# A change to a kernel

A Trainium2 kernel in Tile. Each change is traced through the code before it is run; then its result is given, and at the end why.

## The inputs

From the reference program:

~~~python
kernel_name = 'mk_gnn_resnorm_d4_gnn_r8_44db38'
~~~

The reference program's inputs, by name, type and shape:

~~~text
x: float32 [6250, 128]
src: int32 [100000]
dst: int32 [100000]
edge_attr_128: float32 [100000, 128]
edge_type_3: int32 [100000]
edge_weight: float32 [100000]
L0_gnn_u: float32 [64, 128]
L0_gnn_W0: float32 [128, 384]
L0_gnn_b0: float32 [128]
L0_gnn_W1: float32 [128, 128]
L0_gnn_b1: float32 [128]
L0_gnn_W2: float32 [128, 128]
L0_gnn_b2: float32 [128]
L0_gnn_g0: float32 [128]
L0_gnn_bt0: float32 [128]
L0_gnn_g1: float32 [128]
L0_gnn_bt1: float32 [128]
L0_gnn_g2: float32 [128]
L0_gnn_bt2: float32 [128]
L1_gnn_W: float32 [128, 128]
L1_gnn_b: float32 [128]
L2_gnn_Wmsg: float32 [3, 256, 128]
L2_gnn_bmsg: float32 [3, 128]
L2_gnn_Wupd: float32 [256, 128]
L2_gnn_bupd: float32 [128]
L2_gnn_gamma: float32 [128]
L2_gnn_beta: float32 [128]
L3_gnn_W: float32 [128, 128]
L3_gnn_b: float32 [128]
L3_gnn_gamma: float32 [128]
L3_gnn_beta: float32 [128]
~~~

## The kernel

This version passes the check below. Parts that the changes do not touch are left out, as marked.

~~~python
import math
from contextlib import ExitStack
import concourse.bass as bass
import concourse.tile as tile
from concourse import mybir
from concourse._compat import with_exitstack
from concourse.masks import make_identity
F32 = mybir.dt.float32
F16 = mybir.dt.float16
BF16 = mybir.dt.bfloat16
I32 = mybir.dt.int32
AF = mybir.ActivationFunctionType
OP = mybir.AluOpType
AX = mybir.AxisListType
N, E, D = 6250, 100000, 128
NW = 49
NP = NW * 128
NB = 13
CH = E // 128
ET = E - CH * 128
UN = 11
# ... lines 22 to 28 stand in the diff
TW = 640.0
SX = 1024.0
SY = 256.0
SWT = 4096.0
def quant(q, sg):
    q = min(max(q, 0.0), 1.0)
    return N * q * q + sg * 2.0 * N * q * math.sqrt(q * (1.0 - q) / E)
def window(c0, c1, sg=6.0, pad=3):
    lo = int(math.floor(quant(128.0 * c0 / E, -sg))) - pad
    hi = int(math.ceil(quant(128.0 * c1 / E, sg))) + pad + 1
    return max(lo, 0), min(hi, NP)
WIN = [window(c, c + 1) for c in range(NCH)]
WINB = [window(CB * b, CB * b + CB, 5.0) for b in range(NBD)]
def cols(bands, k):
    return min(512, WINB[bands - 1][1] - 512 * k)
def blocks(bands):
    return (WINB[bands - 1][1] + 511) // 512
def pairs(bands, k):
    hi = WINB[bands - 1][1]
    r = []
    for b in range(bands):
        x0, x1 = max(WINB[b][0], 512 * k), min(WINB[b][1], 512 * k + 512, hi)
# ... lines 51 to 56 stand in the diff
    return 128 * (r + 1) <= n - 4.5 * math.sqrt(n)
def ready_band(ratio, r):
    for b in range(NBD):
        if need(E / N * 128.0 * ratio * (b + 1) / NBD, r):
            return b
    return NBD - 1
LEVB = [ready_band(1.0, r) for r in range(NLEV)]
# ... lines 64 to 67 left out
class Gnn:
# ... lines 69 to 72 left out
    def setup(self):
        nc, tc, a = self.nc, self.tc, self.a
        c = self.const
        self.ident = c.tile([128, 128], F32, name="ident")
# ... lines 77 to 79 left out
        ws = ExitStack()
        wt = ws.enter_context(tc.tile_pool(name="wtmp", bufs=1))
        def load(name, src, shape, pool=c):
# ... lines 83 to 91 left out
        w0 = load("w0", a["L0_gnn_W0"], [128, 384], wt)
        w1 = load("w1", a["L0_gnn_W1"], [128, 128], wt)
        w2 = load("w2", a["L0_gnn_W2"], [128, 128], wt)
# ... lines 95 to 109 left out
        with tc.tile_pool(name="wps", bufs=2, space=bass.MemoryType.PSUM) as ps:
            def tr(name, src, pool=c):
# ... lines 112 to 138 left out
            nc.scalar.copy(self.b2[0:3, :], p[0:3, :])
        ws.close()
# ... lines 141 to 147 left out
    def load_x(self, pool):
        nc, a = self.nc, self.a
        self.xn = pool.tile([128, NW, 128], F32, name="xn")
# ... lines 151 to 163 stand in the diff
        for j in range(min(4, NW - 4 * b)):
            self.nc.tensor.transpose(p[:, 128 * j:128 * j + 128],
                                     col[:, 4 * b + j:4 * b + j + 1].to_broadcast([128, 128]), self.ident)
    def bn_fold(self, wk, h, g, bt):
        nc = self.nc
        s = wk.tile([128, NB, 6], F32, name="bns")
        for b in range(NB):
            nc.vector.bn_stats(s[:, b, :], h[:, 512 * b:min(N, 512 * b + 512)])
        mv = wk.tile([128, 2], F32, name="bnm")
        nc.vector.bn_aggr(mv, s)
        sc = wk.tile([128, 2], F32, name="bnc")
        nc.vector.tensor_scalar(sc[:, 0:1], mv[:, 1:2], EPS, None, op0=OP.add)
        nc.scalar.activation(sc[:, 0:1], sc[:, 0:1], AF.Sqrt)
        nc.vector.reciprocal(sc[:, 0:1], sc[:, 0:1])
        nc.vector.tensor_mul(sc[:, 0:1], sc[:, 0:1], g)
# ... lines 179 to 195 left out
    def rows_ap(self, d, b, k):
        return d[512 * b:512 * b + 128 * k].rearrange("(j p) d -> p j d", p=128)
    def stats_block(self, wk, b):
# ... lines 199 to 208 left out
        nc.vector.tensor_scalar(m[:, 0, :k], st[:, :, 6], 0.0, None, op0=OP.is_gt)
        nc.vector.tensor_scalar(m[:, 1, :k], m[:, 0, :k], -1.0, 1.0, op0=OP.mult, op1=OP.add)
# ... lines 211 to 215 left out
        nc.vector.tensor_scalar(st[:, :, 8], st[:, :, 5], 1.0 / SX, None, op0=OP.mult)
        nc.vector.tensor_scalar(st[:, :, 9], st[:, :, 5], 1.0 / SY, None, op0=OP.mult)
    def node_l0(self, vt, done, h=None):
        nc, tc = self.nc, self.tc
        with tc.tile_pool(name="n0p", bufs=2, space=bass.MemoryType.PSUM) as ps, tc.tile_pool(name="n0w", bufs=2) as wk, \
                tc.tile_pool(name="n0h", bufs=1) as hp:
# ... lines 222 to 228 stand in the diff
                nc.tensor.matmul(p[:, :w], self.w0a, xt[:, :w], start=True, stop=False)
                nc.tensor.matmul(p[:, :w], self.w0b, vt(ps, wk, b), start=False, stop=True)
# ... lines 231 to 237 stand in the diff
                bi = wk.tile([128, 1], F32, name="n0bi")
                nc.vector.tensor_add(bi, p[:, 0:1], self.l0b[l + 1])
                for b in range(NB):
# ... lines 241 to 243 left out
                    nc.tensor.matmul(p[:, :w], ws, h[:, s], start=True, stop=True)
                    nc.scalar.activation(h[:, s], p[:, :w], AF.Relu, bias=bi)
            sc = self.bn_fold(wk, h, self.l0g[2], self.l0t[2])
# ... lines 247 to 257 stand in the diff
            p = ps.tile([128, 4, 128], F32, name="fbp")
            for j in range(k):
                n0 = 512 * b + 128 * j
                nc.tensor.matmul(p[:, j, :], h[:, n0:n0 + 128], dg, start=True, stop=False)
                nc.tensor.matmul(p[:, j, :], self.ones, tr, start=False, stop=True)
            y = wk.tile([128, 4, 128], F32, name="fby")
            nc.vector.tensor_add(y[:, 0:k], p[:, 0:k], self.xn[:, 4 * b:4 * b + k, :])
            self.ln(wk, self.xn[:, 4 * b:4 * b + k, :], y, k)
            done(ps, wk, b, k)
    def node_l1(self, ps, wk, b, agg, sc):
# ... lines 268 to 275 left out
        with tc.issue_after(last.ins):
            xt = self.transpose_block(ps, wk, b)
# ... lines 278 to 286 left out
    def node_l2(self, ps, wk, b, agg, sc):
# ... lines 288 to 295 left out
        with tc.issue_after(last.ins):
            xt = self.transpose_block(ps, wk, b)
# ... lines 298 to 337 left out
    def finish_l3(self, h):
        nc, tc = self.nc, self.tc
        with tc.tile_pool(name="f3p", bufs=2, space=bass.MemoryType.PSUM) as ps, tc.tile_pool(name="f3w", bufs=2) as wk:
            sc = self.bn_fold(wk, h, self.l3g, self.l3t)
# ... lines 342 to 357 left out
    def front(self, sc):
        nc, tc, a, c = self.nc, self.tc, self.a, self.fc
        ident = self.ident
        self.idh = sc.tile([128, 128], F16, name="idh")
        nc.vector.tensor_copy(self.idh, ident)
        pi = c.tile([128, 3], I32, name="pi")
        nc.gpsimd.iota(pi[:, 0:1], pattern=[[0, 1]], base=0, channel_multiplier=1)
        nc.vector.tensor_scalar(pi[:, 1:2], pi[:, 0:1], 4, None, op0=OP.arith_shift_right)
        nc.vector.tensor_scalar(pi[:, 2:3], pi[:, 0:1], 15, None, op0=OP.bitwise_and)
        pf = c.tile([128, 3], F32, name="pf")
        nc.vector.tensor_copy(pf, pi)
        nc.vector.tensor_scalar(pf[:, 1:2], pf[:, 1:2], 1.0, None, op0=OP.add)
        nc.vector.tensor_scalar(pf[:, 2:3], pf[:, 2:3], 128.0, None, op0=OP.mult)
        self.iwp = sc.tile([128, CB // 2, NW, 2], F16, name="iwp")
        nc.gpsimd.iota(self.iwp, pattern=[[0, CB // 2], [1, NW], [0, 2]], base=0, channel_multiplier=0,
# ... lines 373 to 380 stand in the diff
        nc.vector.memset(self.sel, 0.0)
        nc.vector.memset(self.sel[:, 33:34], 1.0)
        self.ones16 = c.tile([128, 1], F16, name="ones16")
        nc.vector.memset(self.ones16, 1.0)
        self.ones32 = c.tile([128, 1], F32, name="ones32")
# ... lines 386 to 395 stand in the diff
        self.base = c.tile([NW, NBD + 1], F32, name="base")
        nc.vector.memset(self.base[:, 0:1], 0.0)
        self.cntb = c.tile([NW, NBD], F32, name="cntb")
        self.thr = c.tile([NW, NBD + 1], F32, name="thr")
        nc.sync.dma_start(self.thr, a["const"][4 * NCH:4 * NCH + NW * (NBD + 1)].rearrange("(w b) -> w b", w=NW))
        self.ws = sc.tile([128, NCH], F16, name="ws")
        self.V = sc.tile([128, NCH // 2, 2, 2], F16, name="V")
        self.VD = sc.tile([128, B1 * CB // 2, 3, 2], F16, name="VD")
# ... lines 404 to 412 stand in the diff
                                           ap=[[0, 128], [NCH, 4], [1, NCH]]))
            k1i = wk.tile([128, NBD, CB], I32, name="k1i", bufs=1)
            nc.gpsimd.iota(k1i, pattern=[[0, NBD], [8, CB]], base=0, channel_multiplier=0)
            k1 = wk.tile([128, NBD * CB], F32, name="k1", bufs=1)
            nc.vector.tensor_scalar(k1, k1i.rearrange("p a b -> p (a b)"), pf[:, 1:2], None, op0=OP.add)
# ... lines 418 to 420 left out
            for g in range(8):
                r0 = 102 * g
                R = min(102, NCH - r0)
# ... lines 424 to 438 left out
                nc.vector.tensor_scalar(f[:R, 0], f[:R, 0], float(NP - 1), None, op0=OP.min)
                nc.vector.scalar_tensor_tensor(f[:R, 5], f[:R, 2], float(NP), f[:R, 0], op0=OP.mult, op1=OP.add)
                def tr(src):
                    p = ps.tile([128, 128], F32, name="sm")
                    nc.tensor.transpose(p[:, :R], src, ident[:R, :R])
                    return p[:, :R]
                def pr(x):
                    return x.rearrange("p (c i) -> p c i", i=2)
                sl = slice(r0, r0 + R)
                Vv = self.V.rearrange("p c v i -> p v c i")[:, :, r0 // 2:(r0 + R) // 2, :]
                nc.scalar.copy(self.ws[:, sl], tr(f[:R, 3, :]))
                nc.vector.tensor_scalar(Vv[:, 1], pr(tr(f[:R, 4, :])), pf[:, 2:3], None, op0=OP.add)
                nc.vector.tensor_copy(Vv[:, 0], pr(k1[:, sl]))
                nc.vector.tensor_copy(self.six[:, sl], tr(f[:R, 0, :]))
# ... lines 453 to 458 stand in the diff
                    self.check(wk, v, 0.0, OP.is_lt)
                    self.check(wk, v, win[0:n, q, r0:r0 + r1] if n == 128 else win[0:n, q, r0 + r1 - 1:r0 + r1], OP.is_ge)
                both(self.dl[:, r0:r0 + full], 1, 128, full)
                nd = min(R, B1 * CB - r0)
                if nd > 0:
                    both(db[:, :nd], 3, 128, nd)
                if g == 7:
# ... lines 466 to 483 stand in the diff
        wsv = self.ws.rearrange("p (c i) -> p c i", i=2)
        C2 = slice(17 * b, 17 * b + 17)
        oh = w.tile([128, 17, NW, 2], F16, name="oh")
        nc.vector.tensor_tensor(oh, wsv[:, C2, None, :].to_broadcast([128, 17, NW, 2]), self.iwp, op=OP.is_equal)
        T = ps.tile([128, 512], F32, name="sm")
        for cc in range(CB):
            nc.tensor.matmul(T[0:CB, 0:NW], self.sel[:, 33 - cc:67 - cc], oh[:, cc // 2, :, cc % 2],
                             start=(cc == 0), stop=(cc == CB - 1))
        Ts = w.tile([CB, NW], F16, name="Ts")
        nc.scalar.copy(Ts, T[0:CB, 0:NW])
        cp = ps.tile([128, 512], F32, name="sm")
        nc.tensor.matmul(cp[0:CB, 0:NW], self.U[0:CB, 0:CB], Ts, start=True, stop=True)
        Cs = w.tile([CB, NW], F16, name="Cs")
        nc.scalar.copy(Cs, cp[0:CB, 0:NW])
        cn = ps.tile([128, 512], F32, name="sm")
        nc.tensor.matmul(cn[0:NW, 0:1], Ts, self.ones16[0:CB], start=True, stop=True)
        nc.vector.tensor_copy(self.cntb[:, b:b + 1], cn[0:NW, 0:1])
        nc.vector.tensor_add(self.base[:, b + 1:b + 2], self.base[:, b:b + 1], self.cntb[:, b:b + 1])
        ixf = w.tile([NW, 1], F32, name="ixf")
        nc.vector.scalar_tensor_tensor(ixf, self.base[:, b:b + 1], float(LROW - 128), self.wsb, op0=OP.min, op1=OP.add)
        ix = w.tile([NW, 1], I32, name="ix")
        nc.vector.tensor_copy(ix, ixf)
        prod = w.tile([128, 17, NW, 2], F16, name="prod", bufs=1)
        for q in range(4):
            k = min(5, 17 - 5 * q)
# ... lines 509 to 531 stand in the diff
            cl = self.cell[:, b]
# ... lines 533 to 548 stand in the diff
        nc.vector.tensor_add(L[:, 0], L[:, 0], L[:, 1])
        lp = ps.tile([128, 512], F32, name="sm")
        nc.tensor.transpose(lp[0:NW, 0:128], L[:, 0], self.ident)
# ... lines 552 to 555 left out
    def load_level(self, r, w, ps):
# ... lines 557 to 562 left out
        nc.tensor.transpose(p[:, 0:NW], lf, self.ident[0:NW, 0:NW])
        Li = w.tile([128, 3, NW], I32, name="lvL")
        nc.vector.tensor_copy(Li[:, 0], p[:, 0:NW])
        nc.vector.tensor_scalar(Li[:, 1], Li[:, 0], 7, None, op0=OP.arith_shift_right)
        nc.vector.tensor_scalar(Li[:, 2], Li[:, 0], 127, None, op0=OP.bitwise_and)
# ... lines 568 to 578 stand in the diff
            k = min(3, NW - t0)
            acc = ps.tile([128, 3, 130], F32, name="acc")
            first = True
# ... lines 582 to 596 stand in the diff
            if kk == 0:
                continue
            d = self.S[:, t0:t0 + kk, :]
            if gi == 0:
                nc.scalar.copy(d, acc[:, 0:kk, 0:129])
            else:
                nc.vector.tensor_add(d, d, acc[:, 0:kk, 0:129])
    def l0(self, h1, srt):
        nc, tc = self.nc, self.tc
        groups = [[0], [1], [2, 3], [4, 5, 6], list(range(7, NLEV))]
        with tc.tile_pool(name="gat", bufs=2) as w, tc.tile_pool(name="srp", bufs=2, space=bass.MemoryType.PSUM) as ps:
            sw = srt.enter_context(tc.tile_pool(name="srt", bufs=2, side="right"))
            nxt = 0
            for gi, rs in enumerate(groups):
# ... lines 611 to 615 left out
                lev = {r: self.load_level(r, w, ps) for r in rs}
# ... lines 617 to 620 left out
                if nxt == NBD and srt is not None:
                    srt.close()
                    srt = None
                    hp = h1.enter_context(tc.tile_pool(name="hl1p", bufs=1, side="right"))
                    self.hl1 = hp.tile([128, NW, 2, 128], F16, name="hl1")
                    self.z3 = self.hl1.rearrange("p a b c -> p (a b c)").bitcast(F32).rearrange("p (a c) -> p a c", c=128)
                    self.load_x(hp)
            self.check(w, self.cntb, 128.0, OP.is_gt)
            self.check(w, self.base[:, 1:NBD + 1], self.thr[:, 0:NBD], OP.is_lt)
            self.check(w, self.base[:, NBD:NBD + 1], self.thr[:, NBD:NBD + 1], OP.is_gt)
    def mlp(self):
        nc = self.nc
        rc = self.rc
        nc.vector.tensor_scalar(rc, self.S[:, :, 128], 1.0, None, op0=OP.max)
        nc.vector.reciprocal(rc, rc)
        def vt(ps, wk, b):
# ... lines 637 to 643 stand in the diff
            nc.vector.tensor_copy(t[:, 0:128 * k], p[:, 0:128 * k])
            return t[:, 0:128 * k]
        def done(ps, wk, b, k):
            self.store_hl(self.hl1, self.t1d, b, k)
        self.node_l0(vt, done, h=self.S.rearrange("p w d -> p (w d)"))
    def store_hl(self, hl, d, b, k):
        nc = self.nc
        x = self.xn[:, 4 * b:4 * b + k, :]
        t = hl[:, 4 * b:4 * b + k]
        nc.scalar.activation(t[:, :, 0, :], x, AF.Copy, scale=SX)
        nc.vector.scalar_tensor_tensor(t[:, :, 1, :], x, SX, t[:, :, 0, :], op0=OP.mult, op1=OP.subtract)
        if d is not None:
            nc.sync.dma_start(self.rows_ap(d, b, k), t.rearrange("p j h d -> p j (h d)"))
    def build(self):
        nc, tc = self.nc, self.tc
        wk, ps = self.bw, self.bp
        for k in range(blocks(B1)):
            specs = [("t", B1, F16, self.at[k])]
            if k < blocks(B2):
# ... lines 663 to 719 stand in the diff
        table = {1: self.t1d, 2: self.t2d, 3: self.t3d}[l]
        nbd = {1: B1, 2: B2, 3: B3}[l]
        c0 = CB * nbd
        kd = blocks(nbd)
        WG = 7
        with tc.tile_pool(name="lw", bufs=2) as wk, tc.tile_pool(name="lp", bufs=1, space=bass.MemoryType.PSUM) as ps:
# ... lines 726 to 731 left out
            tails = {b: [c for c in range(c0, NCH) if touch(c, b)] for b in range(NB)}
            acc, sta, dfin = {}, {}, set()
            def bank(b):
                if b not in acc:
                    if tails[b]:
                        acc[b] = ps.tile([128, 512], F32, name="lacc", bufs=2)
                        nc.tensor.matmul(acc[b], zero[:, 0:128], zero, start=True, stop=False, skip_group_check=True)
                    else:
                        acc[b] = ps.tile([128, 512], F32, name="lS0" if l == 2 else "ld", bufs=2 if l == 3 else 1)
# ... lines 741 to 760 left out
            def dense(b):
                n = cols(nbd, b)
                if l == 2:
                    S = [ps.tile([128, 512], F32, name=f"lS{v}", bufs=1) for v in range(3)]
                else:
                    A = bank(b)
                for w0 in range(0, NW, WG):
# ... lines 768 to 779 left out
                    for j in range(WG):
                        ws = w0 + j
# ... lines 782 to 795 left out
                if l == 2:
                    sv = []
                    for v in range(3):
                        sv.append(wk.tile([128, 512], F32, name="sv", bufs=3))
                        nc.scalar.activation(sv[v][:, 0:n], S[v][:, 0:n], AF.Copy, scale=SY / SX * (1.0 if v == 0 else 2.0 ** 24))
                    for v in range(3):
                        nc.tensor.matmul(bank(b)[:, 0:n], self.ms[:, v, :], sv[v][:, 0:n], start=(v == 0 and not tails[b]),
                                         stop=False, skip_group_check=True)
                dfin.add(b)
# ... lines 805 to 809 left out
            gen = (x for b in dorder for x in dense(b))
            done = 0
            def stat_bank(b):
# ... lines 813 to 821 stand in the diff
            for i, c in enumerate(range(c0, NCH)):
                lo, hi = WIN[c]
                if l < 3:
                    g = wk.tile([128, 256], F16, name="tg", bufs=12)
                else:
                    g = wk.tile([128, 128], F32, name="tg3", bufs=12)
# ... lines 828 to 835 stand in the diff
                    nc.vector.tensor_scalar(o[:, 0:hi - lo], self.iof[:, 0:hi - lo], self.dl[:, c:c + 1],
                                            self.wt[:, c:c + 1], op0=OP.is_equal, op1=OP.mult)
                    parts = [g]
                for b in range(lo // 512, (hi - 1) // 512 + 1):
                    x0, x1 = max(lo, 512 * b), min(hi, 512 * b + 512)
                    for part in parts:
# ... lines 842 to 848 stand in the diff
                    if tails[b][-1] <= c and (b >= kd or b in dfin):
                        fin.remove(b)
                        finish(b)
            for _ in gen:
# ... lines 853 to 856 left out
            self.finish_l3(h)
    def take_stats(self, ps, wk, b, sta):
# ... lines 859 to 872 stand in the diff
    def y_block(self, ps, wk, b):
        nc = self.nc
        k = min(4, NW - 4 * b)
        xt = self.transpose_block(ps, wk, b)
        for j in range(k):
            n0 = 512 * b + 128 * j
            p = ps.tile([128, 3, 128], F32, name="yps", bufs=1)
            nc.tensor.matmul(p, xt[:, 128 * j:128 * j + 128], self.m2, start=True, stop=True)
            t = wk.tile([128, 3, 2, 128], F16, name="yhl")
            nc.scalar.activation(t[:, :, 0, :], p, AF.Copy, scale=SY)
            nc.vector.scalar_tensor_tensor(t[:, :, 1, :], p, SY, t[:, :, 0, :], op0=OP.mult, op1=OP.subtract)
            nc.sync.dma_start(self.t2d.rearrange("(t n) d -> n t d", t=3)[n0:n0 + 128],
                              t.rearrange("p t h d -> p t (h d)"))
    def fast(self):
        nc, tc, dr = self.nc, self.tc, self.dram
        self.t1d = dr.tile([NP, 256], F16, name="t1d")
        self.t2d = dr.tile([3 * NP, 256], F16, name="t2d")
        self.t3d = dr.tile([NP, 128], F32, name="t3d")
        self.at = [dr.tile([128, NW, cols(B1, k)], F16, name=f"at{k}") for k in range(blocks(B1))]
        self.ae = [dr.tile([128, NW, cols(B2, k)], I32, name=f"ae{k}") for k in range(blocks(B2))]
        self.aw = [dr.tile([128, NW, cols(B3, k)], F32, name=f"aw{k}") for k in range(blocks(B3))]
        with tc.tile_pool(name="fc", bufs=1) as self.fc:
# ... lines 895 to 900 left out
            self.front(srt.enter_context(tc.tile_pool(name="sc", bufs=1, side="right")))
            h1 = ExitStack()
# ... lines 903 to 910 stand in the diff
                self.mlp()
                with tc.tile_pool(name="hsw", bufs=2) as wk, \
                        tc.tile_pool(name="hsp", bufs=1, space=bass.MemoryType.PSUM) as ps:
                    self.head_stats(ps, wk)
                self.build()
# ... lines 916 to 922 stand in the diff
            sq = wk.tile([128, 3, 128], F32, name="gdq")
            nc.scalar.activation(sq, self.m2, AF.Square)
# ... lines 925 to 931 left out
            nc.vector.tensor_scalar(v, s[:, 0:384], 300.0, None, op0=OP.is_gt)
# ... lines 933 to 941 left out
    def gen_agg(self, dst, M, seg, lhs, nper=1):
        nc, tc = self.nc, self.tc
        HB = 7
        with tc.tile_pool(name="gc", bufs=1) as gc, tc.tile_pool(name="gk", bufs=2) as gk, \
                tc.tile_pool(name="gp", bufs=1, space=bass.MemoryType.PSUM) as gp:
            zero = gc.tile([128, 512], F32, name="gz")
            nc.vector.memset(zero, 0.0)
            io = gc.tile([128, 512 * HB], F32, name="gio")
            for half in range(2):
# ... lines 951 to 953 left out
                nc.gpsimd.iota(io, pattern=[[1, 512 * HB]], base=n0, channel_multiplier=0,
                               allow_small_or_imprecise_dtypes=True)
                acc = gp.tile([128, HB, 512], F32, name="gacc")
                for b in range(nb):
                    nc.tensor.matmul(acc[:, b, :], zero[:, 0:128], zero, start=True, stop=False, skip_group_check=True)
                def body(e0, rows, per):
# ... lines 960 to 964 left out
                    for u in range(per):
                        l = get(u)
                        oh = gk.tile([128, 512 * HB], F32, name="goh")
# ... lines 968 to 995 left out
    def lhs_stats(self):
        nc, a = self.nc, self.a
        def f(gk, e0, rows, per):
            ty = self.ld(gk, "gty", a["edge_type_3"], e0, rows, per, I32)
# ... lines 1000 to 1032 left out
    def general(self):
# ... lines 1034 to 1037 left out
        with tc.tile_pool(name="gagg", bufs=1) as ga:
# ... lines 1039 to 1062 left out
            with tc.tile_pool(name="gnp", bufs=2, space=bass.MemoryType.PSUM) as ps, tc.tile_pool(name="gnw", bufs=2) as wk:
                for b in range(NB):
                    self.node_l1(ps, wk, b, blk(b), 5)
                    k = min(4, NW - 4 * b)
                    xt = self.transpose_block(ps, wk, b)
# ... lines 1068 to 1081 left out
            with tc.tile_pool(name="gnh", bufs=1) as hp:
                h = hp.tile([128, NP], F32, name="h3")
                with tc.tile_pool(name="gnp", bufs=2, space=bass.MemoryType.PSUM) as ps, tc.tile_pool(name="gnw", bufs=2) as wk:
                    for b in range(NB):
# ... lines 1086 to 1088 left out
                        for j in range(k):
                            nc.scalar.activation(z[:, j, :], self.xn[:, 4 * b + j, :], AF.Copy,
                                                 scale=self.st[:, 4 * b + j, 6:7])
                            nc.tensor.transpose(p[:, 128 * j:128 * j + 128], z[:, j, :], self.ident)
# ... lines 1093 to 1096 left out
    def rows_to_cols(self, agg, m, c0):
        nc = self.nc
        with self.tc.tile_pool(name="rtc", bufs=2, space=bass.MemoryType.PSUM) as ps:
            for w in range(NW):
                p = ps.tile([128, 512], F32, name="rc")
                nc.tensor.transpose(p[:, 0:m], agg[0:m, 128 * w:128 * w + 128], self.ident[0:m, 0:m])
                nc.vector.tensor_copy(self.st[:, w, c0:c0 + m], p[:, 0:m])
# ... lines 1104 to 1109 stand in the diff
        g.fast()
    if mode == "general":
        g.general()
    elif mode == "both":
        with tc.If(g.guard() > 0):
            g.general()
_INS = ['x', 'src', 'dst', 'edge_attr_128', 'edge_type_3', 'edge_weight', 'L0_gnn_u', 'L0_gnn_W0', 'L0_gnn_b0',
# ... lines 1117 to 1147 left out
~~~

## The check

Each version is built for the chip and then run in the instruction-level simulator with its race detector on. The run must end, and the outputs must be finite and agree with the reference within bounds. A version can fail by a data race, a semaphore race, a deadlock, NaN or inf, wrong values, a read of memory that it has not written, or a refusal by the build. The simulator fills memory that was never written with NaN and refuses most reads of bytes that still belong to an earlier tile. Tile gives a tile its slot at its first write; tiles of one tag take their slots in the order in which the code first writes them, while other ready work may be reordered; a deadlock over slots is found when the kernel is built.

## Change 1, to the kernel above

~~~diff
--- before.py
+++ after.py
@@ -22,7 +22,7 @@
 EPS = 1e-5
 NBD, CB, NCH = 23, 34, 782
 LROW = 2304
-NG = 16
+NG = 10
 NLEV = 17
 NST = 10
 B1, B2, B3 = 18, 14, 15
@@ -51,6 +51,7 @@
         if x0 < x1:
             r.append((b, x0, x1))
     return r
+RC = max(sum(x1 - x0 for _, x0, x1 in pairs(B1, k)) for k in range(blocks(B1)))
 def touch(c, b):
     return WIN[c][0] < min(512 * b + 512, NP) and WIN[c][1] > 512 * b
 def need(n, r):
@@ -151,13 +152,13 @@
         nc.vector.memset(self.xn[:, NW - 1, :], 0.0)
         nc.scalar.dma_start(self.xn[:, 0:NW - 1, :], a["x"][0:128 * (NW - 1)].rearrange("(w p) d -> p w d", p=128))
         nc.scalar.dma_start(self.xn[0:N - 128 * (NW - 1), NW - 1, :], a["x"][128 * (NW - 1):N])
-    def transpose_block(self, ps, wk, b):
+    def transpose_block(self, ps, wk, b, bufs=2):
         nc = self.nc
         k = min(4, NW - 4 * b)
         p = ps.tile([128, 512], F32, name="xtr", bufs=1)
         for j in range(k):
             nc.tensor.transpose(p[:, 128 * j:128 * j + 128], self.xn[:, 4 * b + j, :], self.ident)
-        t = wk.tile([128, 512], F32, name="xt")
+        t = wk.tile([128, 512], F32, name="xt", bufs=bufs)
         nc.scalar.copy(t[:, 0:128 * k], p[:, 0:128 * k])
         return t
     def bcast(self, p, col, b):
@@ -222,7 +223,7 @@
             if h is None:
                 h = hp.tile([128, NP], F32, name="h")
             for b in range(NB):
-                xt = self.transpose_block(ps, wk, b)
+                xt = self.transpose_block(ps, wk, b, bufs=1)
                 w = min(512, NP - 512 * b)
                 s = slice(512 * b, 512 * b + w)
                 p = ps.tile([128, 512], F32, name="n0")
@@ -231,7 +232,7 @@
                 nc.scalar.activation(h[:, s], p[:, :w], AF.Relu, bias=self.b0)
             for l in range(2):
                 sc = self.bn_fold(wk, h, self.l0g[l], self.l0t[l])
-                ws = wk.tile([128, 128], F32, name="n0ws")
+                ws = wk.tile([128, 128], F32, name="n0ws", bufs=1)
                 nc.vector.tensor_scalar(ws, self.w12[l], sc[:, 0:1], None, op0=OP.mult)
                 p = ps.tile([128, 512], F32, name="n0")
                 nc.tensor.matmul(p[:, 0:1], self.w12[l], sc[:, 1:2], start=True, stop=True)
@@ -247,11 +248,11 @@
             self.finish_bn(ps, wk, h, sc, done)
     def finish_bn(self, ps, wk, h, sc, done):
         nc = self.nc
-        dg = wk.tile([128, 128], F32, name="fbd")
+        dg = wk.tile([128, 128], F32, name="fbd", bufs=1)
         nc.vector.tensor_scalar(dg, self.ident, sc[:, 0:1], None, op0=OP.mult)
         p = ps.tile([128, 512], F32, name="fbp")
         nc.tensor.transpose(p[0:1, 0:128], sc[:, 1:2], self.ident)
-        tr = wk.tile([1, 128], F32, name="fbt")
+        tr = wk.tile([1, 128], F32, name="fbt", bufs=1)
         nc.scalar.copy(tr, p[0:1, 0:128])
         for b in range(NB):
             k = min(4, NW - 4 * b)
@@ -373,8 +374,10 @@
                        allow_small_or_imprecise_dtypes=True)
         self.io = c.tile([128, 648], F16, name="io")
         nc.gpsimd.iota(self.io, pattern=[[1, 648]], base=0, channel_multiplier=0, allow_small_or_imprecise_dtypes=True)
-        self.iof = c.tile([128, 256], F32, name="iof")
-        nc.vector.tensor_copy(self.iof, self.io[:, 0:256])
+        self.iop = c.tile([128, 648, 2], F16, name="iop")
+        nc.vector.tensor_copy(self.iop, self.io[:, :, None].to_broadcast([128, 648, 2]))
+        self.iof = c.tile([128, 176], F32, name="iof")
+        nc.vector.tensor_copy(self.iof, self.io[:, 0:176])
         self.U = sc.tile([128, 128], F16, name="U")
         nc.vector.tensor_scalar(self.U, self.io[:, 0:128], pf[:, 0:1], None, op0=OP.is_gt)
         self.sel = sc.tile([128, 67], F16, name="sel")
@@ -386,10 +389,6 @@
         nc.vector.memset(self.ones32, 1.0)
         self.zero16 = c.tile([128, 512], F16, name="zero16")
         nc.vector.memset(self.zero16, 0.0)
-        self.rsel = sc.tile([CB, CB, 128], F16, name="rsel")
-        nc.gpsimd.iota(self.rsel, pattern=[[1, CB], [0, 128]], base=0, channel_multiplier=0,
-                       allow_small_or_imprecise_dtypes=True)
-        nc.vector.tensor_scalar(self.rsel, self.rsel, pf[0:CB, 0:1], None, op0=OP.is_equal)
         self.wsb = sc.tile([NW, 1], F32, name="wsb")
         nc.vector.tensor_scalar(self.wsb, pf[0:NW, 0:1], float(LROW), None, op0=OP.mult)
         self.lst = self.dram.tile([NW * LROW, 1], I32, name="lst")
@@ -404,9 +403,9 @@
         self.six = c.tile([128, NCH], I32, name="six")
         self.yix = c.tile([128, NCH], I32, name="yix")
         self.dl = c.tile([128, NCH], F32, name="dl")
+        self.dh = c.tile([128, NCH], F16, name="dh")
         self.wt = c.tile([128, NCH], F32, name="wt")
-        self.sta = c.tile([128, NCH, 6], F16, name="sta")
-        nc.vector.memset(self.sta[:, :, 0], 1.0)
+        self.sta = c.tile([128, NCH, 5], F16, name="sta")
         with tc.tile_pool(name="fw", bufs=2) as wk, tc.tile_pool(name="fp", bufs=2, space=bass.MemoryType.PSUM) as ps:
             win = wk.tile([128, 4, NCH], F32, name="win", bufs=1)
             nc.sync.dma_start(win, bass.AP(tensor=a["const"].tensor, offset=a["const"].offset,
@@ -453,6 +452,7 @@
                 nc.vector.tensor_copy(self.yix[:, sl], tr(f[:R, 5, :]))
                 pd = tr(f[:R, 1, :])
                 nc.vector.tensor_sub(self.dl[:, sl], pd, win[:, 0, sl])
+                nc.vector.tensor_copy(self.dh[:, sl], self.dl[:, sl])
                 db = wk.tile([128, 102], F32, name="db")
                 nc.vector.tensor_sub(db[:, :R], pd, win[:, 2, sl])
                 def both(v, q, n, r1):
@@ -466,18 +466,18 @@
                     both(self.dl[0:ET, r0 + full:r0 + R], 1, ET, R)
                 ty = tr(f[:R, 2, :])
                 for q in range(3):
-                    nc.vector.tensor_scalar(self.sta[:, sl, 1 + q], ty, float(q), None, op0=OP.is_equal)
+                    nc.vector.tensor_scalar(self.sta[:, sl, q], ty, float(q), None, op0=OP.is_equal)
                 pw = tr(wf[:R, :])
                 nc.scalar.copy(self.wt[:, sl], pw)
-                nc.scalar.activation(self.sta[:, sl, 4], pw, AF.Copy, scale=SWT)
-                nc.vector.scalar_tensor_tensor(self.sta[:, sl, 5], pw, SWT, self.sta[:, sl, 4], op0=OP.mult, op1=OP.subtract)
+                nc.scalar.activation(self.sta[:, sl, 3], pw, AF.Copy, scale=SWT)
+                nc.vector.scalar_tensor_tensor(self.sta[:, sl, 4], pw, SWT, self.sta[:, sl, 3], op0=OP.mult, op1=OP.subtract)
                 if nd > 0:
                     Dv = self.VD.rearrange("p c v i -> p v c i")[:, :, r0 // 2:(r0 + nd) // 2, :]
                     nc.vector.tensor_scalar(db[:, :nd], db[:, :nd], 0.0, TW - 1.0, op0=OP.max, op1=OP.min)
                     nc.vector.scalar_tensor_tensor(Dv[:, 0], pr(ty[:, :nd]), TW, pr(db[:, :nd]), op0=OP.mult, op1=OP.add)
                     nc.vector.tensor_scalar(Dv[:, 0], Dv[:, 0], 1.0, None, op0=OP.add)
-                    nc.scalar.copy(Dv[:, 1], pr(self.sta[:, r0:r0 + nd, 4]))
-                    nc.scalar.copy(Dv[:, 2], pr(self.sta[:, r0:r0 + nd, 5]))
+                    nc.scalar.copy(Dv[:, 1], pr(self.sta[:, r0:r0 + nd, 3]))
+                    nc.scalar.copy(Dv[:, 2], pr(self.sta[:, r0:r0 + nd, 4]))
     def sort_band(self, b, w, ps):
         nc = self.nc
         NV = 5 if b < B1 else 2
@@ -509,23 +509,30 @@
             S = ps.tile([128, 5, NW, 2], F32, name="S")
             nc.tensor.matmul(S[:, 0:k], self.U, oh[:, 5 * q:5 * q + k], start=True, stop=False, skip_group_check=True)
             for j in range(2 * k):
-                nc.tensor.matmul(S[:, j // 2, :, j % 2], self.rsel[:, 10 * q + j, :], Cs, start=False,
+                nc.tensor.matmul(S[:, j // 2, :, j % 2], self.idh[0:CB, 10 * q + j:10 * q + j + 1].to_broadcast([CB, 128]), Cs, start=False,
                                  stop=(j == 2 * k - 1), skip_group_check=True)
             nc.vector.tensor_mul(prod[:, 5 * q:5 * q + k], oh[:, 5 * q:5 * q + k], S[:, 0:k])
         sp = ps.tile([128, 512], F32, name="sm")
         for j in range(NW):
             nc.tensor.matmul(sp[:, 0:CB], self.idh, prod[:, :, j, :], start=(j == 0), stop=(j == NW - 1))
-        sl = w.tile([128, CB], F32, name="sl")
-        nc.scalar.copy(sl, sp[:, 0:CB])
-        pv = w.tile([128, 17, NV, NW, 2], F16, name="pv", bufs=1)
-        for v in range(NV):
-            src = self.V[:, C2, v, None, :] if v < 2 else self.VD[:, C2, v - 2, None, :]
-            nc.vector.tensor_tensor(pv[:, :, v], oh, src.to_broadcast([128, 17, NW, 2]), op=OP.mult)
+        sl = w.tile([128, CB // 2, 2], F16, name="sl")
+        nc.scalar.copy(sl.rearrange("p a b -> p (a b)"), sp[:, 0:CB])
+        os = w.tile([128, CB // 2, 128, 2], F16, name="os", bufs=1)
+        for h0, h1 in ((0, 8), (8, 17)):
+            n = h1 - h0
+            nc.vector.tensor_tensor(os[:, h0:h1], self.iop[:, None, 0:128, :].to_broadcast([128, n, 128, 2]),
+                                    sl[:, h0:h1, None, :].to_broadcast([128, n, 128, 2]), op=OP.is_equal)
         ce = ps.tile([128, 512], F32, name="sm")
-        for cc in range(CB):
-            os = w.tile([128, 128], F16, name="os", bufs=6)
-            nc.vector.tensor_scalar(os, self.io[:, 0:128], sl[:, cc:cc + 1], None, op0=OP.is_equal)
-            nc.tensor.matmul(ce[:, 0:NV * NW], os, pv[:, cc // 2, :, :, cc % 2], start=(cc == 0), stop=(cc == CB - 1))
+        for h0, h1 in ((0, 9), (9, 17)):
+            n = h1 - h0
+            pv = w.tile([128, 9, 5, NW, 2], F16, name="pv", bufs=1)
+            for v in range(NV):
+                src = self.V[:, :, v] if v < 2 else self.VD[:, :, v - 2]
+                nc.vector.tensor_tensor(pv[:, 0:n, v], oh[:, h0:h1],
+                                        src[:, 17 * b + h0:17 * b + h1, None, :].to_broadcast([128, n, NW, 2]), op=OP.mult)
+            for cc in range(2 * h0, 2 * h1):
+                nc.tensor.matmul(ce[:, 0:NV * NW], os[:, cc // 2, :, cc % 2], pv[:, cc // 2 - h0, 0:NV, :, cc % 2],
+                                 start=(cc == 0), stop=(cc == CB - 1))
         cs = w.tile([128, NV, NW], F32, name="cs")
         nc.scalar.copy(cs.rearrange("p a b -> p (a b)"), ce[:, 0:NV * NW])
         if b < B1:
@@ -533,16 +540,18 @@
             i2 = w.tile([128, 2, NW], I32, name="i2")
             nc.vector.tensor_copy(i2[:, 0], cs[:, 1])
             nc.vector.tensor_scalar(i2[:, 1], i2[:, 0], 127, None, op0=OP.bitwise_and)
-            nc.vector.tensor_copy(cl[:, 0], i2[:, 1])
+            nc.vector.tensor_copy(cl[:, 0, 0:NW], i2[:, 1])
             gt = w.tile([128, 4, NW], F32, name="gt")
             nc.vector.tensor_scalar(gt[:, 0], cs[:, 2], TW, None, op0=OP.is_gt)
             nc.vector.tensor_scalar(gt[:, 1], cs[:, 2], 2.0 * TW, None, op0=OP.is_gt)
             nc.vector.tensor_add(gt[:, 2], gt[:, 0], gt[:, 1])
-            nc.vector.scalar_tensor_tensor(cl[:, 1], gt[:, 2], -TW, cs[:, 2], op0=OP.mult, op1=OP.add)
-            nc.vector.scalar_tensor_tensor(gt[:, 2], cs[:, 2], 0.0, gt[:, 0], op0=OP.is_gt, op1=OP.subtract)
-            nc.vector.tensor_sub(gt[:, 3], gt[:, 0], gt[:, 1])
-            nc.vector.scalar_tensor_tensor(cl[:, 2], gt[:, 3], 65536.0, gt[:, 2], op0=OP.mult, op1=OP.add)
-            nc.vector.tensor_copy(cl[:, 3:5], cs[:, 3:5])
+            nc.vector.scalar_tensor_tensor(cl[:, 1, 0:NW], gt[:, 2], -TW, cs[:, 2], op0=OP.mult, op1=OP.add)
+            if b < B2:
+                nc.vector.scalar_tensor_tensor(gt[:, 2], cs[:, 2], 0.0, gt[:, 0], op0=OP.is_gt, op1=OP.subtract)
+                nc.vector.tensor_sub(gt[:, 3], gt[:, 0], gt[:, 1])
+                nc.vector.scalar_tensor_tensor(self.celle[:, b, 0:NW], gt[:, 3], 65536.0, gt[:, 2], op0=OP.mult, op1=OP.add)
+            if b < B3:
+                nc.vector.tensor_copy(cl[:, 2:4, 0:NW], cs[:, 3:5])
         L = w.tile([128, 2, NW], F32, name="L")
         nc.vector.tensor_scalar(L[:, 0], cs[:, 0], 0.0, float(4352 * 128 * b), op0=OP.is_gt, op1=OP.mult)
         nc.vector.scalar_tensor_tensor(L[:, 1], cs[:, 0], 2048.0, cs[:, 1], op0=OP.mult, op1=OP.add)
@@ -568,11 +577,10 @@
         f = w.tile([128, 3, NW], F32, name="lvg")
         nc.vector.tensor_scalar(f[:, 0], Li[:, 1], -16.0, 0.0, op0=OP.add, op1=OP.max)
         nc.vector.tensor_scalar(f[:, 1], Li[:, 1], 0.0, 1000.0, op0=OP.is_equal, op1=OP.mult)
-        sl = w.tile([128, NW], F32, name="lvs", bufs=11)
-        nc.vector.tensor_add(sl, f[:, 1], Li[:, 2])
+        nc.vector.tensor_add(self.slv[:, :, r], f[:, 1], Li[:, 2])
         ei = w.tile([128, NW], I32, name="lve", bufs=11)
         nc.vector.tensor_copy(ei, f[:, 0])
-        return ei, sl
+        return ei
     def l0_group(self, gi, rs, lev, w, ps):
         nc, a = self.nc, self.a
         for t0 in range(0, NW, 3):
@@ -582,15 +590,21 @@
             for j in range(k):
                 ws = t0 + j
                 rr = [r for r in rs if ws < NW - 1 or r < LEV48]
+                oh = {}
+                for q in range(0, len(rr), 4):
+                    n = len(rr[q:q + 4])
+                    o = w.tile([128, 4, 128], F32, name="goh", bufs=2)
+                    nc.vector.tensor_tensor(o[:, 0:n], self.iof[:, None, 0:128].to_broadcast([128, n, 128]),
+                                            self.slv[:, ws, rr[q]:rr[q] + n, None].to_broadcast([128, n, 128]), op=OP.is_equal)
+                    for i in range(n):
+                        oh[rr[q] + i] = o[:, i]
                 for i, r in enumerate(rr):
-                    ei, sl = lev[r]
+                    ei = lev[r]
                     g = self.G[:, self.ng % NG]
                     self.ng += 1
                     nc.gpsimd.indirect_dma_start(out=g[:, 0:128], out_offset=None, in_=a["edge_attr_128"],
                                                  in_offset=bass.IndirectOffsetOnAxis(ap=ei[:, ws:ws + 1], axis=0))
-                    o = w.tile([128, 128], F32, name="goh", bufs=4)
-                    nc.vector.tensor_scalar(o, self.iof[:, 0:128], sl[:, ws:ws + 1], None, op0=OP.is_equal)
-                    nc.tensor.matmul(acc[:, j, 0:129], o, g[:, 0:129], start=first, stop=(i == len(rr) - 1),
+                    nc.tensor.matmul(acc[:, j, 0:129], oh[r], g[:, 0:129], start=first, stop=(i == len(rr) - 1),
                                      skip_group_check=True)
                     first = False
             kk = k if rs[0] < LEV48 or t0 + k < NW else k - 1
@@ -637,7 +651,7 @@
             k = min(4, NW - 4 * b)
             p = ps.tile([128, 512], F32, name="vtp", bufs=1)
             for j in range(k):
-                v = wk.tile([128, 128], F32, name="ve")
+                v = wk.tile([128, 128], F32, name="ve", bufs=1)
                 nc.vector.tensor_scalar(v, self.S[:, 4 * b + j, 0:128], rc[:, 4 * b + j:4 * b + j + 1], None, op0=OP.mult)
                 nc.tensor.transpose(p[:, 128 * j:128 * j + 128], v, self.ident)
             t = wk.tile([128, 512], F32, name="vtt", bufs=1)
@@ -663,57 +677,82 @@
                 specs.append(("e", B2, I32, self.ae[k]))
             if k < blocks(B3):
                 specs.append(("w", B3, F32, self.aw[k]))
-            stage = {}
-            for ws in range(NW):
-                par = {b: (x0, x1) for b, x0, x1 in pairs(B1, k)}
-                rhs, oh = {}, {}
-                for b, (x0, x1) in par.items():
-                    o = wk.tile([128, 512], F16, name="br", bufs=10)
-                    l0 = WINB[b][0]
-                    nc.vector.tensor_scalar(o[:, 0:x1 - x0], self.io[:, x0 - l0 + 1:x1 - l0 + 1],
-                                            self.cell[:, b, 1, ws:ws + 1], None, op0=OP.is_equal)
-                    rhs[b] = o
+            for w0 in range(0, NW, 4):
+                wn = min(4, NW - w0)
+                w2 = (wn + 1) // 2
+                par = pairs(B1, k)
+                def pv(x):
+                    return x[:, w0:w0 + 2 * w2].rearrange("p (a i) -> p a i", i=2)
+                rhs, hot = {}, {}
+                off = 0
+                r = wk.tile([128, 2, RC, 2], F16, name="br", bufs=2)
+                for b, x0, x1 in par:
+                    n, l0 = x1 - x0, WINB[b][0]
+                    rhs[b] = r[:, 0:w2, off:off + n, :]
+                    off += n
+                    nc.vector.tensor_tensor(rhs[b], self.iop[:, None, x0 - l0 + 1:x1 - l0 + 1, :].to_broadcast([128, w2, n, 2]),
+                                            pv(self.cell[:, b, 1])[:, :, None, :].to_broadcast([128, w2, n, 2]), op=OP.is_equal)
+                    hot[b] = wk.tile([128, 2, 128, 2], F16, name="bh", bufs=9)
+                    nc.vector.tensor_tensor(hot[b][:, 0:w2], self.iop[:, None, 0:128, :].to_broadcast([128, w2, 128, 2]),
+                                            pv(self.cell[:, b, 0])[:, :, None, :].to_broadcast([128, w2, 128, 2]), op=OP.is_equal)
                 for nm, nb, dt, dst in specs:
                     nco = cols(nb, k)
                     bs = pairs(nb, k)
-                    p = ps.tile([128, 512], F32, name="bA", bufs=2)
-                    todo = [(b, x0, x1, q) for b, x0, x1 in bs for q in {"t": (-1,), "e": (2,), "w": (3, 4)}[nm]]
-                    for i, (b, x0, x1, q) in enumerate(todo):
-                        l = wk.tile([128, 128], BF16 if nm == "e" else F16, name="bl" + nm, bufs=4)
-                        if q < 0:
-                            nc.vector.tensor_scalar(l, self.io[:, 0:128], self.cell[:, b, 0, ws:ws + 1], None, op0=OP.is_equal)
-                        else:
-                            nc.vector.tensor_scalar(l, self.io[:, 0:128], self.cell[:, b, 0, ws:ws + 1],
-                                                    self.cell[:, b, q, ws:ws + 1], op0=OP.is_equal, op1=OP.mult)
-                        nc.tensor.matmul(p[:, x0 - 512 * k:x1 - 512 * k], l, rhs[b][:, 0:x1 - x0], start=(i == 0),
-                                         stop=(i == len(todo) - 1), skip_group_check=True)
-                    if ws % 2 == 0:
-                        stage[nm] = wk.tile([128, 2, 512], dt, name="bs" + nm, bufs=2)
-                    nc.scalar.activation(stage[nm][:, ws % 2, 0:nco], p[:, 0:nco], AF.Copy,
-                                         scale=1.0 / SWT if nm == "w" else 1.0)
-                    if ws % 2 == 1 or ws == NW - 1:
-                        w0 = ws - ws % 2
-                        nc.sync.dma_start(dst[:, w0:ws + 1, :], stage[nm][:, 0:ws + 1 - w0, 0:nco])
+                    todo = []
+                    for b, x0, x1 in bs:
+                        for m in self.masks(nm, b):
+                            l = hot[b]
+                            if m is not None:
+                                l = wk.tile([128, 2, 128, 2], BF16 if nm == "e" else F16, name="bl" + nm,
+                                            bufs=8 if nm == "e" else 14)
+                                nc.vector.tensor_tensor(l[:, 0:w2], hot[b][:, 0:w2],
+                                                        pv(m)[:, :, None, :].to_broadcast([128, w2, 128, 2]), op=OP.mult)
+                            todo.append((b, x0, x1, l))
+                    for j in range(wn):
+                        if j % 2 == 0:
+                            stage = wk.tile([128, 2, 512], dt, name="bs" + nm, bufs=2)
+                        p = ps.tile([128, 512], F32, name="bA", bufs=2)
+                        for i, (b, x0, x1, l) in enumerate(todo):
+                            nc.tensor.matmul(p[:, x0 - 512 * k:x1 - 512 * k], l[:, j // 2, :, j % 2],
+                                             rhs[b][:, j // 2, 0:x1 - x0, j % 2], start=(i == 0),
+                                             stop=(i == len(todo) - 1), skip_group_check=True)
+                        nc.scalar.activation(stage[:, j % 2, 0:nco], p[:, 0:nco], AF.Copy,
+                                             scale=1.0 / SWT if nm == "w" else 1.0)
+                        if j % 2 == 1 or j == wn - 1:
+                            j0 = j - j % 2
+                            nc.sync.dma_start(dst[:, w0 + j0:w0 + j + 1, :], stage[:, 0:j + 1 - j0, 0:nco])
+    def masks(self, nm, b):
+        if nm == "t":
+            return [None]
+        if nm == "e":
+            return [self.celle[:, b]]
+        return [self.cell[:, b, 2], self.cell[:, b, 3]]
     def head_stats(self, ps, wk):
         nc = self.nc
         self.hblk = [b for b in range(NB) if all(c < CB * B1 for c in range(NCH) if touch(c, b))]
         for b in self.hblk:
             sta = ps.tile([128, 512], F32, name="lsta", bufs=1)
             nc.tensor.matmul(sta, self.zero16[:, 0:128], self.zero16, start=True, stop=False, skip_group_check=True)
-            for c in range(NCH):
-                if touch(c, b):
-                    self.stat_chunk(wk, sta, b, c)
+            cs = [c for c in range(NCH) if touch(c, b)]
+            for i in range(0, len(cs), 2):
+                self.stat_chunks(wk, sta, b, cs[i:i + 2])
             self.take_stats(ps, wk, b, sta)
-    def stat_chunk(self, wk, sta, b, c, o=None):
-        nc = self.nc
-        lo, hi = WIN[c]
-        x0, x1 = max(lo, 512 * b), min(hi, 512 * b + 512)
-        if o is None:
-            o = wk.tile([128, 256], F16, name="so", bufs=4)
-            nc.vector.tensor_scalar(o[:, x0 - lo:x1 - lo], self.io[:, x0 - lo:x1 - lo], self.dl[:, c:c + 1], None,
-                                    op0=OP.is_equal)
-        nc.tensor.matmul(sta[0:6, x0 - 512 * b:x1 - 512 * b], self.sta[:, c, :], o[:, x0 - lo:x1 - lo],
-                         start=False, stop=False, skip_group_check=True)
+    def hot2(self, wk, cs):
+        nc = self.nc
+        w = max(WIN[c][1] - WIN[c][0] for c in cs)
+        o = wk.tile([128, 176, 2], F16, name="o2", bufs=4)
+        n = len(cs)
+        nc.vector.tensor_tensor(o[:, 0:w, 0:n], self.iop[:, 0:w, 0:n],
+                                self.dh[:, None, cs[0]:cs[0] + n].to_broadcast([128, w, n]), op=OP.is_equal)
+        return [o[:, :, i] for i in range(n)]
+    def stat_chunks(self, wk, sta, b, cs, os=None):
+        nc = self.nc
+        for c, o in zip(cs, os or self.hot2(wk, cs)):
+            lo, hi = WIN[c]
+            x0, x1 = max(lo, 512 * b), min(hi, 512 * b + 512)
+            if x0 < x1:
+                nc.tensor.matmul(sta[0:5, x0 - 512 * b:x1 - 512 * b], self.sta[:, c, :], o[:, x0 - lo:x1 - lo],
+                                 start=False, stop=False, skip_group_check=True)
     def layer(self, l):
         nc, tc = self.nc, self.tc
         ix = self.yix if l == 2 else self.six
@@ -813,9 +852,9 @@
                 if b not in sta:
                     sta[b] = ps.tile([128, 512], F32, name="lsta", bufs=2)
                     nc.tensor.matmul(sta[b], zero[:, 0:128], zero, start=True, stop=False, skip_group_check=True)
-                    for c in range(c0):
-                        if touch(c, b):
-                            self.stat_chunk(wk, sta[b], b, c)
+                    cs = [c for c in range(c0) if touch(c, b)]
+                    for i in range(0, len(cs), 2):
+                        self.stat_chunks(wk, sta[b], b, cs[i:i + 2])
                 return sta[b]
             nt = NCH - c0
             fin = [b for b in range(NB) if tails[b]]
@@ -828,8 +867,9 @@
                 nc.gpsimd.indirect_dma_start(out=g, out_offset=None, in_=table,
                                              in_offset=bass.IndirectOffsetOnAxis(ap=ix[:, c:c + 1], axis=0))
                 if l < 3:
-                    o = wk.tile([128, 256], F16, name="to", bufs=4)
-                    nc.vector.tensor_scalar(o[:, 0:hi - lo], self.io[:, 0:hi - lo], self.dl[:, c:c + 1], None, op0=OP.is_equal)
+                    if i % 2 == 0:
+                        pair = self.hot2(wk, list(range(c, min(NCH, c + 2))))
+                    o = pair[i % 2]
                     parts = [g[:, 0:128], g[:, 128:256]]
                 else:
                     o = wk.tile([128, 256], F32, name="to3", bufs=4)
@@ -842,7 +882,7 @@
                         nc.tensor.matmul(bank(b)[:, x0 - 512 * b:x1 - 512 * b], part, o[:, x0 - lo:x1 - lo],
                                          start=False, stop=False, skip_group_check=True)
                     if l == 1 and b not in self.hblk:
-                        self.stat_chunk(wk, stat_bank(b), b, c, o)
+                        self.stat_chunks(wk, stat_bank(b), b, [c], [o])
                 while done * nt < (i + 1) * steps and next(gen, None) is None and done < steps:
                     done += 1
                 for b in list(fin):
@@ -859,14 +899,16 @@
         nc = self.nc
         k = min(4, NW - 4 * b)
         t = wk.tile([8, 512], F32, name="tst")
-        nc.scalar.copy(t[0:6], sta[0:6])
+        nc.scalar.copy(t[0:5], sta[0:5])
         p = ps.tile([128, 4, 8], F32, name="xtr", bufs=1)
         for j in range(k):
-            nc.tensor.transpose(p[:, j, 0:6], t[0:6, 128 * j:128 * j + 128], self.ident[0:6, 0:6])
+            nc.tensor.transpose(p[:, j, 0:5], t[0:5, 128 * j:128 * j + 128], self.ident[0:5, 0:5])
         s = self.st[:, 4 * b:4 * b + k]
-        nc.vector.tensor_copy(s[:, :, 0:4], p[:, 0:k, 0:4])
+        nc.vector.tensor_copy(s[:, :, 1:4], p[:, 0:k, 0:3])
+        nc.vector.tensor_add(s[:, :, 0], s[:, :, 1], s[:, :, 2])
+        nc.vector.tensor_add(s[:, :, 0], s[:, :, 0], s[:, :, 3])
         t2 = wk.tile([128, 4, 2], F32, name="tst2")
-        nc.vector.tensor_copy(t2[:, 0:k], p[:, 0:k, 4:6])
+        nc.vector.tensor_copy(t2[:, 0:k], p[:, 0:k, 3:5])
         nc.vector.tensor_add(s[:, :, 4], t2[:, 0:k, 0], t2[:, 0:k, 1])
         nc.vector.tensor_scalar(s[:, :, 4], s[:, :, 4], 1.0 / SWT, None, op0=OP.mult)
         self.stats_block(wk, b)
@@ -903,8 +945,10 @@
             with tc.tile_pool(name="l0s", bufs=1) as sp, tc.tile_pool(name="bw", bufs=2) as self.bw, \
                     tc.tile_pool(name="bp", bufs=2, space=bass.MemoryType.PSUM) as self.bp:
                 self.S = sp.tile([128, NW, 129], F32, name="S0")
-                self.cell = sp.tile([128, B1, 5, NW], F32, name="cell")
+                self.cell = sp.tile([128, B1, 4, NW + 1], F16, name="cell")
+                self.celle = sp.tile([128, B2, NW + 1], BF16, name="celle")
                 self.G = sp.tile([128, NG, 132], F32, name="G")
+                self.slv = sp.tile([128, NW, NLEV], F32, name="slv")
                 self.ng = 0
                 nc.vector.memset(self.G[:, :, 128:129], 1.0)
                 self.l0(h1, srt)
@@ -916,7 +960,15 @@
             with h1, tc.tile_pool(name="hp", bufs=1) as self.hp:
                 self.hl2 = self.hp.tile([128, NW, 2, 128], F16, name="hl2")
                 for l in (1, 2, 3):
+                    if self.stop == l:
+                        break
                     self.layer(l)
+                if self.stop:
+                    for b in range(NB):
+                        if b < NB - 1:
+                            nc.sync.dma_start(self.rows_ap(self.out, b, 4), self.xn[:, 4 * b:4 * b + 4, :])
+                        else:
+                            nc.sync.dma_start(self.out[512 * b:N], self.xn[0:N - 512 * b, 4 * b, :])
     def guard(self):
         nc, tc = self.nc, self.tc
         with tc.tile_pool(name="gdp", bufs=1, space=bass.MemoryType.PSUM) as ps, tc.tile_pool(name="gdw", bufs=1) as wk:
@@ -1104,6 +1156,9 @@
 @with_exitstack
 def kernel_body(ctx: ExitStack, tc: tile.TileContext, a: dict, out: bass.AP, mode="both"):
     g = Gnn(ctx, tc, a, out)
+    g.stop = 0
+    if mode.startswith("stop"):
+        g.stop = int(mode[4:])
     g.setup()
     g.alloc_state()
     if mode != "general":
~~~

### Trace

**1. Inventory, in diff order.**
- Constants: `NG` goes from 16 to 10, and `RC` is new.
- `transpose_block` takes `bufs`. Tags `xt`, `n0ws`, `fbd`, `fbt`, `ve` get one slot in `node_l0`.
- `front`: new `iop` [128,648,2] F16; `iof` shrinks to 176 columns; `rsel` is removed; new `dh`; `sta` goes from 6 to 5 columns, with indices shifted by one.
- `sort_band`: a broadcast `idh` column replaces `rsel`. `sl` becomes F16, `os` becomes one large tile, and `pv` is made in two halves.
- `cell` becomes [128,18,4,50] F16, and `celle` [128,14,50] BF16 is new.
- Levels: `slv` replaces the `lvs` tiles. `goh` holds four levels per tile, with 2 slots.
- `build` goes by groups of four `ws`. Tags are `br` (2 slots), `bh` (9), `ble` (8), `blw` (14).
- Statistics: `hot2`, `stat_chunks`, and five rows in `take_stats`.
- `fast` and `kernel_body`: `g.stop`.

**2. `iof` and `hot2` widths.** Is 176 enough for every `WIN[c]`? With q = c/782, the width is about 12σ + 16q + 7 plus rounding, where σ = 12500·q·sqrt(q(1-q)/1e5). At q = 0.75, σ = 12.84, so 154.1 + 12 = 166.1. At q = 0.8 the sum is 164.6. With floor, ceil and the 7 of padding, the width is at most 175. Both `iof[:, 0:hi - lo]` and `o[:, 0:w, 0:n]` stay inside 176.

**3. `dh`.** It is written by `nc.vector.tensor_copy(self.dh[:, sl], self.dl[:, sl])` in each of the 8 trips. Offsets below 176 are exact in F16. A larger value cannot round down to one below 176. In `layer`, `i % 2 == 0` makes a pair for c and c+1. `c0 = 34*nbd` is even, as is 782, so every pair is full; `i` counts from 0, so every odd `i` finds its pair.

**4. `sta` with five columns.** Types sit in 0..2, weight parts in 3..4. The matmul writes `sta[0:5]`, and the copy and transposes use 0:5. The count is rebuilt as `s1 + s2 + s3`, one type per edge. `VD` reads columns 3 and 4 after they are written. Consistent.

**5. `rsel` replaced.** `rsel[k, j, :]` was 1 where k = j. `idh[0:CB, j:j+1]` broadcast to [34,128] holds the same values. `idh` is F16 in SBUF, and the last index is 10·3 + 3 = 33. The operand keeps its partitions in dim 0, with a zero free step, so the result is the same.

**6. `sort_band` halves.** `h0,h1` = (0,9) and (9,17) give cc 0..17 and 18..33, with `start` at 0 and `stop` at 33. `pv[:, cc // 2 - h0, 0:NV, :, cc % 2]` reads index 0..8, then 0..7. All of these are written for v < NV. The second `pv` waits for the single slot, which the first half's matmuls release without needing the second. `os` is filled over 0:8 and 8:17 before it is read. Closed.

**7. `goh` slots.** The last group has levels 7..16, ten in all, so three tiles are first written in the code before any matmul. Does the third block on the first? The release of tile 0 needs only the matmuls of the first four levels. These depend on tile 0, the gathers and `acc`, and not on tile 2. Other ready work may pass the waiting write, so no cycle arises. `slv[:, ws, rr[q]:rr[q]+n]` is a contiguous run of levels that `load_level` has written. `G` is a tracked tile, so ten slots only delay the gathers.

**8. `build` slots.** A band b has its centre edge near 11.84·b². For k = 0, b = 6 starts near 426 and b = 7 near 580 - 28 - 3 = 549, so seven bands take part. Later blocks have fewer. The need is 7 `bh` tiles of 9, 7 `ble` of 8, and 14 `blw` of 14. All are live through the `j` loop, and they fit. `RC` covers the sum of the widths by its definition.

**9. Space.** `bw` grows by roughly 30 KB, while `l0s` falls from about 51 KB to 42 KB and `sc` loses 8.7 KB. The constants and the `gat` tiles are partly left out, so no full total can be formed.

**10. Padded column of `cell`, the group arithmetic.** `NW = 49`, and the loop is `for w0 in range(0, NW, 4)`.
- First trip, w0 = 0: wn = 4, w2 = 2, so `pv(x)` = `x[:, 0:4]`.
- Middle trip, w0 = 24: columns 24..27.
- Last trip, w0 = 48: wn = 1, w2 = (1+1)//2 = 1, so `pv(x)` = `x[:, 48:50]`, which includes column 49.

Who writes column 49?
- `nc.vector.tensor_copy(cl[:, 0, 0:NW], i2[:, 1])` stops at 48.
- `cl[:, 1, 0:NW]` and `cl[:, 2:4, 0:NW]` stop at 48.
- `self.celle[:, b, 0:NW]` stops at 48.
- In `fast`, the lines after the allocations are `self.ng = 0` and a memset of `self.G[:, :, 128:129]`. No memset touches `cell` or `celle`.

Could a left-out line write it? `celle` is a new name, so unchanged lines cannot name it, and every printed write of it is the one above. For `cell`, the earlier shape had no column 49 to fill.

**11. Does anything keep the read away?** In the last trip the operand is `pv(self.cell[:, b, 1])[:, :, None, :].to_broadcast([128, w2, n, 2])`, with i = 0 and i = 1 both inside it. The instruction therefore reads column 49. The matmul uses only `j = 0`, hence `[:, 0, :, 0]`, so the bad lane never enters a product. That protects the output values but not the read itself. For `e`, `hot * pv(celle)` also multiplies by the unwritten bytes. If they hold the NaN fill, the i = 1 lane of `l` becomes NaN.

The `l0s` pool opens after `front` has closed its `fw` pool, so these bytes may instead have belonged to an earlier tile, and such a read is refused. Under either history, the bytes were not written under these names.

**12. Remaining places.** In `take_stats`, the transposes read `t[0:5]`, all written. `g.stop` is 0 unless the mode starts with "stop", so no layer is skipped. The one-slot tags in `node_l0` each have readers that do not need the next tile, so they only serialise.

**13. Weighing.** The slot counts, widths and index shifts close. The space total stays open. The read of column 49 occurs on every schedule in the last group of `build`, first at k = 0, w0 = 48, through `cell[:, b, 1]`. A pass would need the check to ignore a read whose lane is discarded. A NaN report through the product with `celle` is the nearest rival. The forecast is a refused read of memory not written.

Verdict before the run: it reads memory that it has not written, or goes out of bounds (chance of passing: 13 in 100).

### Result

The version read memory that it had not written, or went out of bounds.

~~~text
RuntimeError: Attempt to read data for sbuf tensor cell_766 (id: 145) accessed memory that's potentially conflicting with
  - lz_296 (line 417, id: 81)
~~~

## Trying a fix

Step 10 of the trace found this fault, and step 11 its form. The message names `cell_766` as the tile read; `lz_296` (line 417) is the earlier tile whose bytes column 49 still holds. `celle` has the same unwritten column. Zeroing column `NW` of both before `self.l0` supplies the missing write.

~~~diff
--- before.py
+++ after.py
@@ -948,4 +948,6 @@
                 self.cell = sp.tile([128, B1, 4, NW + 1], F16, name="cell")
                 self.celle = sp.tile([128, B2, NW + 1], BF16, name="celle")
+                nc.vector.memset(self.cell[:, :, :, NW:NW + 1], 0.0)
+                nc.vector.memset(self.celle[:, :, NW:NW + 1], 0.0)
                 self.G = sp.tile([128, NG, 132], F32, name="G")
                 self.slv = sp.tile([128, NW, NLEV], F32, name="slv")
~~~

The two memsets write exactly the columns that the last group of `build` reads beyond `NW`; columns 0 to 48 keep their printed writers, including bands below `B3` only where they are read. No tile grows, so the space that already built is unchanged. The unused lane becomes finite and still enters no product kept by a matmul. A later fault hidden by this stop, such as a partial write in `hot2`, remains the main risk. Chance of passing: 85 in 100.

The patched version passed the check.

The run confirms that with both memsets the version builds, ends and agrees with the reference; it was not run on a chip. The patch cures the fault and gives up none of the change, at the cost of two small writes. The `celle` memset was not tested alone. The forecast's "exactly the columns" is too narrow: for bands 15 to 17 it also clears column 49 of `self.cell[:, b, 2]` and `self.cell[:, b, 3]`, which `build` does not read.

## Why change 1 failed

The deciding rule is the check's own: most reads of bytes that still belong to an earlier tile are refused, and here that holds even though the lane read is discarded. A padded column is part of the tile's shape, but only a write makes its bytes the tile's own. The kernel before the change read only `ws:ws + 1` with `ws` below 49, which protected it.

By the code a chip's result would not suffer: column 49 feeds only lane i = 1, and with wn = 1 the matmul takes `l[:, j // 2, :, j % 2]` at j = 0 only. Not run on a chip.

The trace in hindsight. The forecast was right, and for the right cause. Step 10 decided it, and step 11 rightly kept the unused lane apart from the refused read and allowed for an earlier tile's bytes, which the message confirms. Recounted: window width at most 175, 7 bands at k = 0, `l0s` 51,372 to 42,496 bytes per partition. The rival in step 13, NaN through the `celle` product, did not come first; the patched version clears that column too. Step 9 left the space total open because of left-out lines; that the patched version passes settles it, along with the slot counts in steps 7 and 8.

To carry over. When a loop is regrouped, its count is not a multiple of the group, and a buffer is padded to fit, compare the last trip's read slice with every write's slice; a padded column whose lane is discarded needs either a write before the read or a read slice that leaves it out.
